# A change to a kernel

A Trainium2 kernel in Tile for eight cores. Each change is traced through the code before it is run; then its result is given, and at the end why.

## The inputs

From the reference program:

~~~python
kernel_name = 'mk_prb_d1_jaxref_r8_7717f1'
~~~

The reference program's inputs, by name, type and shape, before any split over the cores:

~~~text
L0_attn_hidden_states: bfloat16 [2, 512, 256]
L0_attn_q_w: bfloat16 [256, 2048]
L0_attn_k_w: bfloat16 [256, 2048]
L0_attn_v_w: bfloat16 [256, 2048]
L0_attn_q_conv_w: bfloat16 [2048, 4]
L0_attn_k_conv_w: bfloat16 [2048, 4]
L0_attn_v_conv_w: bfloat16 [2048, 4]
L0_attn_f_w1: bfloat16 [256, 128]
L0_attn_f_w2: bfloat16 [128, 2048]
L0_attn_b_w: bfloat16 [256, 16]
L0_attn_A_log: bfloat16 [16]
L0_attn_dt_bias: bfloat16 [2048]
L0_attn_g_w1: bfloat16 [256, 128]
L0_attn_g_w2: bfloat16 [128, 2048]
L0_attn_g_b2: bfloat16 [2048]
L0_attn_o_norm_w: bfloat16 [128]
L0_attn_o_w: bfloat16 [2048, 256]
L0_ffn_SU_ug: bfloat16 [256]
L0_ffn_SU_dp: bfloat16 [1024]
L0_ffn_Wscale_ug: bfloat16 [2048]
L0_ffn_Wscale_dp: bfloat16 [256]
L0_ffn_W_up: bfloat16 [1024, 256]
L0_ffn_W_gate: bfloat16 [1024, 256]
L0_ffn_W_down: bfloat16 [256, 1024]
~~~

## The kernel

This version passes the check below.

~~~python
import contextlib
import numpy as np
import ml_dtypes
from concourse import mybir
import concourse.bass as bass
F32 = mybir.dt.float32
BF = mybir.dt.bfloat16
U16 = mybir.dt.uint16
ACT = mybir.ActivationFunctionType
ALU = mybir.AluOpType
GRP = ("core_b", "hbm")
P = 128
def input_shard_spec():
    col = (None, GRP)
    row = (GRP, None)
    a = "L0_attn_"
    f = "L0_ffn_"
    return {
        a + "hidden_states": ("core_a", None, None),
        a + "q_w": col, a + "k_w": col, a + "v_w": col,
        a + "q_conv_w": row, a + "k_conv_w": row, a + "v_conv_w": row,
        a + "f_w2": col, a + "g_w2": col, a + "b_w": col,
        a + "A_log": (GRP,), a + "dt_bias": (GRP,), a + "g_b2": (GRP,),
        a + "o_w": row,
        f + "SU_dp": (GRP,), f + "W_up": row, f + "W_gate": row,
    }
def _hadamard(n):
    h = np.ones((1, 1))
    while h.shape[0] < n:
        h = np.block([[h, h], [h, -h]])
    return h
def _consts():
    t = np.arange(P)
    segs = []
    for l in range(7):
        b = 1 << l
        up = (t // b) % 2 == 1
        ref = t // (2 * b) * 2 * b + b - 1
        m = np.zeros((P, P))
        for i in range(P):
            if up[i]:
                m[ref[i] + 1:i + 1, i] = 1
            elif l:
                m[i + 1:ref[i] + 1, i] = 1
            else:
                m[i, i] = 1
        segs.append(m)
    segs.append(np.triu(np.ones((P, P))))
    segs.append(np.tril(np.ones((P, P)), -1))
    seg = np.concatenate(segs, 1)
    r, c = t[:, None] % 32, np.arange(32)[None]
    masks = []
    for l in range(5):
        b = 1 << l
        masks.append((r // (2 * b) == c // (2 * b)) & ((r // b) % 2 == 1) & ((c // b) % 2 == 0))
    am = np.concatenate(masks, 1)
    pm = np.concatenate([(r // (2 << l) == c // (2 << l)) & ((c >> l) % 2 == 1) & ((r >> l) % 2 == 0) for l in range(5)] + [r == c], 1)
    eye32 = (r == c)
    had = _hadamard(256).reshape(2, P, 256).transpose(1, 0, 2).reshape(P, 512)
    main = np.concatenate([np.eye(P), eye32, am, had, np.eye(P) * 0.25], 1).astype(ml_dtypes.bfloat16)
    return main, seg.astype(ml_dtypes.bfloat16), pm.astype(np.uint16), np.repeat(_hadamard(4), P, 0).astype(np.float32)
def kernel(tc, ins, outs):
    nc = tc.nc
    A = {k[len("L0_attn_"):]: v for k, v in ins.items() if k.startswith("L0_attn_")}
    Fn = {k[len("L0_ffn_"):]: v for k, v in ins.items() if k.startswith("L0_ffn_")}
    out = outs[0]
    c_main, c_seg, c_pm, c_sgn = _consts()
    d_main = nc.inline_tensor(c_main, name="c_main")
    d_seg = nc.inline_tensor(c_seg, name="c_seg")
    d_pm = nc.inline_tensor(c_pm, name="c_pm")
    d_sgn = nc.inline_tensor(c_sgn, name="c_sgn")
    V, S, G, T = nc.vector, nc.scalar, nc.gpsimd, nc.tensor
    with tc.sbuf_pool(name="one", bufs=1) as one, tc.sbuf_pool(name="rot", bufs=2) as rot, \
            tc.sbuf_pool(name="ebuf", bufs=12) as ebuf, tc.sbuf_pool(name="kbuf", bufs=4) as kbuf, \
            tc.psum_pool(name="pe", bufs=2) as ppe, tc.psum_pool(name="plv", bufs=2) as plv, \
            tc.psum_pool(name="pmm", bufs=2) as pmm, tc.psum_pool(name="pblk", bufs=2) as pblk:
        share = {"base": "wd", "ev1": "diak", "ev2": "diaq", "ev3": "diav", "kq610": "wk", "kq611": "wq", "kq612": "wv", "kq613": "wup",
                 "et61": "prek"}
        def sb(name, shape, dt=BF):
            return one.tile(shape, dt, name=name, tag=share.get(name, name))
        def ptile(kind, shape=(P, 512), dt=F32, name="ps"):
            pool, tag = {"ep": (ppe, "ep"), "lv": (plv, "lv"), "mm": (pmm, "mm"), "blk": (pblk, "blk")}[kind]
            return pool.tile(list(shape), dt, name=name, tag=tag)
        def bc(ap, shape):
            return ap.broadcast_to(shape)
        def flat(ap):
            return ap.rearrange("p a b -> p (a b)")
        groups = {}
        def act(group, **kw):
            i = S.activation(**kw)
            groups.setdefault(group, []).append(getattr(i, "ins", i))
            return i
        def behind(*names):
            st = contextlib.ExitStack()
            for n in names:
                for i in groups.get(n, []):
                    st.enter_context(tc.issue_after(i))
            return st
        pl = S.preload_act_table_set("sqrt_and_others")
        groups["pls"] = [getattr(pl, "ins", pl)]
        x = sb("x", [P, 4, 256])
        xv = A["hidden_states"][0].rearrange("(t p) d -> p t d", p=P)
        nc.sync.dma_start(out=x[:, 0:2], in_=xv[:, 0:2])
        nc.sync.dma_start(out=x[:, 2:4], in_=xv[:, 2:4])
        cm = sb("cm", [P, c_main.shape[1]])
        nc.sync.dma_start(out=cm[:], in_=d_main[:, :])
        ident, eye32 = cm[:, 0:128], cm[:, 128:160]
        amask = cm[:, 160:320].rearrange("p (l j) -> p l j", l=5)
        had = cm[:, 320:832].rearrange("p (k d) -> p k d", k=2)
        identq = cm[:, 832:960]
        wup = sb("wup", [P, 2, 2, 256])
        nc.sync.dma_start(out=wup[:, 0], in_=Fn["W_up"].rearrange("(t p) d -> p t d", p=P))
        nc.sync.dma_start(out=wup[:, 1], in_=Fn["W_gate"].rearrange("(t p) d -> p t d", p=P))
        cw, W = {}, {}
        def load_w(n):
            W[n] = sb("w" + n, [P, 2, 512])
            nc.sync.dma_start(out=W[n][:], in_=A[n + "_w"].rearrange("(k p) n -> p k n", p=P))
        def load_cw(n):
            cw[n] = sb("cw" + n, [P, 4, 4])
            nc.sync.dma_start(out=cw[n][:], in_=A[n + "_conv_w"].rearrange("(h p) t -> p h t", p=P))
        fw1 = sb("fw1", [P, 2, 128])
        nc.sync.dma_start(out=fw1[:], in_=A["f_w1"].rearrange("(k p) n -> p k n", p=P))
        load_cw("k")
        load_w("k")
        fw2 = sb("fw2", [P, 512])
        nc.sync.dma_start(out=fw2[:], in_=A["f_w2"][:, :])
        dtb = sb("dtb", [1, 512])
        nc.sync.dma_start(out=dtb[:], in_=A["dt_bias"][:].rearrange("(o n) -> o n", o=1))
        load_cw("q")
        load_w("q")
        seg = sb("seg", [P, 9, 128])
        nc.sync.dma_start(out=seg[:], in_=d_seg[:, :].rearrange("p (l t) -> p l t", l=9))
        pm = sb("pm", [P, 6, 32], U16)
        nc.sync.dma_start(out=pm[:], in_=d_pm[:, :].rearrange("p (l j) -> p l j", l=6))
        load_cw("v")
        load_w("v")
        pid = nc.sync.partition_id()
        s_idx = pid % 4
        wsc = sb("wsc", [P, 2, 2])
        for ug in range(2):
            nc.sync.dma_start(out=wsc[:, ug], in_=Fn["Wscale_ug"][bass.ds(s_idx * 256 + ug * 1024, 256)].rearrange("(t p) -> p t", p=P))
        sgn = sb("sgn", [P, 4], F32)
        nc.sync.dma_start(out=sgn[:], in_=d_sgn[bass.ds(s_idx * 128, 128), :])
        wd = sb("wd", [P, 2, 1024])
        nc.sync.dma_start(out=wd[:], in_=Fn["W_down"].rearrange("(t p) i -> p t i", p=P))
        ow = sb("ow", [P, 4, 256])
        nc.sync.dma_start(out=ow[:], in_=A["o_w"].rearrange("(h p) d -> p h d", p=P))
        epsln = sb("epsln", [P, 1], F32)
        G.memset(epsln[:], 1e-5)
        su = sb("su", [P, 2])
        G.dma_start(out=su[:], in_=Fn["SU_ug"][:].rearrange("(k p) -> p k", p=P))
        onesr = sb("onesr", [1, P])
        G.memset(onesr[:], 1.0)
        pre = {n: sb(f"pre{n}", [P, 4, 516]) for n in "kqv"}
        for n in "kqv":
            G.memset(pre[n][:, :, 0:3], 0.0)
        ones = sb("ones", [P, 1])
        G.memset(ones[:], 1.0)
        alog = sb("alog", [P, 4])
        G.dma_start(out=alog[:], in_=A["A_log"][:].rearrange("(o n) -> o n", o=1).broadcast_to([P, 4]))
        bw = sb("bw", [P, 2, 4])
        G.dma_start(out=bw[:], in_=A["b_w"].rearrange("(k p) n -> p k n", p=P))
        gw1 = sb("gw1", [P, 2, 128])
        G.dma_start(out=gw1[:], in_=A["g_w1"].rearrange("(k p) n -> p k n", p=P))
        gw2 = sb("gw2", [P, 512])
        G.dma_start(out=gw2[:], in_=A["g_w2"][:, :])
        gb2 = sb("gb2", [P, 4])
        G.dma_start(out=gb2[:], in_=A["g_b2"][:].rearrange("(h p) -> p h", p=P))
        wdp = sb("wdp", [P, 2])
        G.dma_start(out=wdp[:], in_=Fn["Wscale_dp"][:].rearrange("(k p) -> p k", p=P))
        sudp = sb("sudp", [P, 2])
        G.dma_start(out=sudp[:], in_=Fn["SU_dp"][:].rearrange("(k p) -> p k", p=P))
        onw = sb("onw", [P, 1])
        G.dma_start(out=onw[:], in_=A["o_norm_w"][:].rearrange("(p o) -> p o", o=1))
        phalf = sb("phalf", [P, 8], F32)
        G.memset(phalf[:], 0.5)
        RB = [sb(f"RB{g}", [P, 8, 128]) for g in range(2)]
        PF = [sb(f"PF{g}", [P, 8, 128]) for g in range(2)]
        T64 = [sb(f"T64{g}", [64, 8, 64]) for g in range(2)]
        Pc = [sb(f"Pc{g}", [P, 8, 32]) for g in range(2)]
        for g in range(2):
            G.memset(Pc[g][:], 0.0)
            G.memset(RB[g][:], 0.0)
            G.memset(T64[g][:], 0.0)
            G.memset(PF[g][:], 0.0)
        xnT = sb("xnT", [P, 2, 512])
        st = sb("st", [P, 4, 6], F32)
        mv = sb("mv", [P, 4, 2], F32)
        rstd = sb("rstd", [P, 4], F32)
        xn = sb("xn", [P, 4, 256])
        for t in range(4):
            V.bn_stats(out=st[:, t], in_=x[:, t])
            V.bn_aggr(out=mv[:, t], in_=st[:, t])
        with behind("pls"):
            act("sqrt", out=rstd[:], in_=mv[:, :, 1], func=ACT.Sqrt, bias=epsln[:, 0:1])
        V.reciprocal(out=rstd[:], in_=rstd[:])
        for t in range(4):
            V.tensor_scalar(out=xn[:, t], in0=x[:, t], scalar1=mv[:, t, 0:1], scalar2=rstd[:, t:t + 1], op0=ALU.subtract, op1=ALU.mult)
        for k in range(2):
            tp = ptile("mm", dt=BF)
            for t in range(4):
                T.transpose(tp[:, t * 128:t * 128 + 128], xn[:, t, k * 128:k * 128 + 128], ident)
            if k:
                S.activation(out=xnT[:, k], in_=tp[:], func=ACT.Copy)
            else:
                V.tensor_copy(xnT[:, k], tp[:])
        wT = sb("wT", [P, 2, 2, 256])
        for ug in range(2):
            tp = ptile("blk", dt=BF)
            for k in range(2):
                for t in range(2):
                    T.transpose(tp[:, k * 256 + t * 128:k * 256 + t * 128 + 128], wup[:, ug, t, k * 128:k * 128 + 128], ident)
            S.activation(out=wT[:, :, ug], in_=tp[:].rearrange("p (k i) -> p k i", k=2), func=ACT.Copy)
        wp = sb("wp", [P, 2, 512])
        suh = sb("suh", [P, 2], F32)
        V.tensor_scalar(out=suh[:], in0=su[:], scalar1=1.0 / 16, scalar2=None, op0=ALU.mult)
        for m in range(2):
            ps = ptile("blk")
            for k in range(2):
                T.matmul(ps[:], lhsT=had[:, k, m * 128:m * 128 + 128], rhs=wT[:, k].rearrange("p u i -> p (u i)"), start=k == 0, stop=k == 1)
            S.activation(out=wp[:, m], in_=ps[:], func=ACT.Copy, scale=suh[:, m:m + 1])
        h1T = sb("h1T", [P, 512])
        ps = ptile("mm")
        for k in range(2):
            T.matmul(ps[:], lhsT=fw1[:, k], rhs=xnT[:, k], start=k == 0, stop=k == 1)
        V.tensor_copy(h1T[:], ps[:])
        spl = [sb(f"spl{c}", [P, 512]) for c in range(4)]
        with behind("sqrt"):
            for c in range(4):
                ps = ptile("ep" if c < 2 else "lv")
                T.matmul(ps[:], lhsT=h1T[:, c * 128:c * 128 + 128], rhs=fw2[:], start=True, stop=False)
                T.matmul(ps[:], lhsT=onesr[:], rhs=dtb[:], start=False, stop=True)
                act("softplus", out=spl[c][:], in_=ps[:], func=ACT.Softplus)
        dia = {n: sb(f"dia{n}", [P, 4, 4, 128]) for n in "kqv"}
        kT = [[sb(f"kT{g}{h}", [P, 256]) for h in range(4)] for g in range(2)]
        qT = [[sb(f"qT{g}{h}", [P, 256]) for h in range(4)] for g in range(2)]
        def mkdiag(n, h):
            V.tensor_tensor(out=dia[n][:, h], in0=bc(ident.unsqueeze(1), [P, 4, 128]), in1=bc(cw[n][:, h].unsqueeze(2), [P, 4, 128]), op=ALU.mult)
        def proj(n, h, g):
            ps = ptile("blk", (P, 256))
            for k in range(2):
                T.matmul(ps[:], lhsT=W[n][:, k, h * 128:h * 128 + 128], rhs=xnT[:, k, g * 256:g * 256 + 256], start=k == 0, stop=k == 1)
            if g == 0 and n == "k":
                V.tensor_copy(pre[n][:, h, 3 + 256 * g:259 + 256 * g], ps[:])
            else:
                S.activation(out=pre[n][:, h, 3 + 256 * g:259 + 256 * g], in_=ps[:], func=ACT.Copy)
        def conv(n, h, g, group):
            ps = ptile("lv" if g == 0 else "blk", (P, 256))
            for t in range(4):
                T.matmul(ps[:], lhsT=dia[n][:, h, t], rhs=pre[n][:, h, 256 * g + t:256 * g + t + 256], start=t == 0, stop=t == 3)
            dst = (kT if n == "k" else qT)[g][h]
            th = rot.tile([P, 256], BF, name="th", tag="th")
            act(group, out=th[:], in_=ps[:], func=ACT.Tanh, scale=0.5)
            V.scalar_tensor_tensor(out=dst[:], in0=th[:], scalar=1.0, in1=ps[:], op0=ALU.add, op1=ALU.mult)
        jobs = [(n, h) for h in range(4) for n in "kq"]
        def qk(g, group):
            for j in range(len(jobs) + 2):
                if j < len(jobs):
                    if g == 0:
                        mkdiag(*jobs[j])
                    proj(*jobs[j], g)
                if j >= 2:
                    conv(*jobs[j - 2], g, group)
        bet = sb("bet", [P, 16], F32)
        with behind("softplus"):
            qk(0, "siluA")
            ps = ptile("mm", (P, 16))
            for c in range(4):
                for k in range(2):
                    T.matmul(ps[:, c * 4:c * 4 + 4], lhsT=xnT[:, k, c * 128:c * 128 + 128], rhs=bw[:, k], start=k == 0, stop=k == 1)
            act("siluA", out=bet[:], in_=ps[:], func=ACT.Tanh, scale=0.5)
        V.tensor_scalar(out=bet[:], in0=bet[:], scalar1=0.5, scalar2=0.5, op0=ALU.mult, op1=ALU.add)
        nA = sb("nA", [P, 4], F32)
        ssq = [sb(f"ssq{g}", [P, 16], F32) for g in range(2)]
        bp = [sb(f"bp{g}", [P, 8], F32) for g in range(2)]
        nbp = [sb(f"nbp{g}", [P, 8], F32) for g in range(2)]
        irk = [sb(f"irk{g}", [P, 8], F32) for g in range(2)]
        weps = [sb(f"weps{g}", [P, 8], F32) for g in range(2)]
        Mb = [sb(f"Mb{g}", [P, 5, 8, 32]) for g in range(2)]
        def norms(g):
            for j, src, eng in ((0, kT, V), (1, qT, G)):
                ssp = ptile("mm", (P, 8))
                for h in range(4):
                    sq = rot.tile([P, 256], BF, name="sq", tag="sq%d" % j)
                    eng.tensor_tensor(out=sq[:], in0=src[g][h][:], in1=src[g][h][:], op=ALU.mult)
                    for c in range(2):
                        T.matmul(ssp[:, c * 4 + h:c * 4 + h + 1], lhsT=sq[:, c * 128:c * 128 + 128], rhs=ones[:], start=True, stop=True)
                V.tensor_scalar(out=ssq[g][:, j * 8:j * 8 + 8], in0=ssp[:], scalar1=4e-6, scalar2=None, op0=ALU.add)
                if j == 0:
                    V.reciprocal(out=bp[g][:], in_=ssq[g][:, 0:8])
                    V.tensor_tensor(out=bp[g][:], in0=bp[g][:], in1=bet[:, g * 8:g * 8 + 8], op=ALU.mult)
                    for l in range(5):
                        G.tensor_tensor(out=Mb[g][:, l], in0=bc(amask[:, l].unsqueeze(1), [P, 8, 32]), in1=bc(bp[g][:].unsqueeze(2), [P, 8, 32]), op=ALU.mult)
            G.tensor_scalar(out=nbp[g][:], in0=bp[g][:], scalar1=-1.0, scalar2=None, op0=ALU.mult)
            G.tensor_tensor(out=irk[g][:], in0=ssq[g][:, 0:8], in1=phalf[:], op=ALU.pow)
            G.tensor_scalar(out=weps[g][:], in0=ssq[g][:, 8:16], scalar1=1e-5 * 128, scalar2=None, op0=ALU.mult)
        kend = [sb(f"kend{g}", [P, 8, 128]) for g in range(2)]
        KQ6 = {}
        ET6 = {}
        def prep(g):
            exg = f"exp{g}"
            Al = [sb(f"A{g}{l}", [P, 8, 32]) for l in range(5)]
            def decay(h, sl, et):
                n = len(sl)
                ep = ptile("ep", (P, 2, n, 128))
                for c in range(2):
                    T.matmul(ep[:, c].rearrange("p l t -> p (l t)"), lhsT=spl[2 * g + c][:, h * 128:h * 128 + 128], rhs=seg[:, sl[0]:sl[0] + n].rearrange("p l t -> p (l t)"), start=True, stop=True)
                act(exg, out=et if sl[0] == 6 else et[:], in_=ep[:], func=ACT.Exp, scale=nA[:, h:h + 1])
            ET6[g] = sb(f"et6{g}", [P, 4, 2, 2, 128])
            ets = {}
            for sl in ((0, 1), (2, 3), (4, 5), (6, 7)):
                if sl[0] == 4:
                    yield
                for h in range(4):
                    ets[h, sl] = ET6[g][:, h] if sl[0] == 6 else ebuf.tile([P, 2, 2, 128], BF, name="et", tag="et")
                    decay(h, sl, ets[h, sl])
            for h in range(4):
                ets[h] = rot.tile([P, 2, 1, 128], BF, name="ete", tag="ete%d" % h)
                decay(h, (8,), ets[h])
            yield
            def scaled(h, sl):
                et = ets[h, sl]
                kq = kbuf.tile([P, 2, 2, 2, 128], BF, name="kq", tag="kq")
                for j, src in ((0, kT), (1, qT)):
                    s3 = src[g][h][:].rearrange("p (c o t) -> p c o t", c=2, o=1)
                    V.tensor_tensor(out=kq[:, j], in0=et[:], in1=bc(s3, [P, 2, 2, 128]), op=ALU.mult)
                return et, kq
            def take(l, ps):
                V.tensor_tensor(out=Al[l][:], in0=ps[:, :, 0:32], in1=Mb[g][:, l], op=ALU.mult)
                V.copy_predicated(Pc[g][:], bc(pm[:, l].unsqueeze(1), [P, 8, 32]), ps[:, :, 32:64])
            def blk(m):
                return slice(32 * m, 32 * m + 32)
            l0 = ptile("lv", (P, 8, 64))
            l1 = ptile("lv", (P, 8, 64))
            for h in range(4):
                et, kq = scaled(h, (0, 1))
                for c in range(2):
                    u = c * 4 + h
                    for m in range(4):
                        T.matmul(l0[blk(m), u, 0:32], lhsT=kq[:, 0, c, 0, blk(m)], rhs=kT[g][h][:, c * 128 + 32 * m:c * 128 + 32 * m + 32], start=True, stop=True, tile_position=(0, 32 * m))
                    for m in range(4):
                        T.matmul(l0[blk(m), u, 32:64], lhsT=kT[g][h][:, c * 128 + 32 * m:c * 128 + 32 * m + 32], rhs=kq[:, 1, c, 0, blk(m)], start=True, stop=True, tile_position=(0, 32 * m))
                    for m in range(4):
                        T.matmul(l1[blk(m), u], lhsT=kq[:, 0, c, 1, blk(m)], rhs=kq[:, :, c, 1, blk(m)], start=True, stop=True, tile_position=(0, 32 * m))
            take(0, l0)
            take(1, l1)
            def inverse_step(l, Tc, Rc):
                x1 = ptile("mm", (P, 8, 32))
                for u in range(8):
                    for m in range(4):
                        T.matmul(x1[blk(m), u], lhsT=Al[l][blk(m), u], rhs=Rc[blk(m), u], start=True, stop=True, tile_position=(32 * m, 32 * m))
                x1s = rot.tile([P, 8, 32], BF, name="x1s", tag="x1s")
                S.activation(out=x1s[:], in_=x1[:], func=ACT.Copy)
                d = ptile("mm", (P, 8, 32))
                for u in range(8):
                    for m in range(4):
                        T.matmul(d[blk(m), u], lhsT=x1s[blk(m), u], rhs=Tc[blk(m), u], start=True, stop=True, tile_position=(32 * m, 32 * m))
                Tn = sb(f"T{g}{l}", [P, 8, 32])
                V.tensor_tensor(out=Tn[:], in0=Tc[:], in1=d[:], op=ALU.subtract)
                Rn = sb(f"R{g}{l}", [P, 8, 32])
                V.transpose(out=flat(Rn[:]), in_=flat(Tn[:]))
                return Tn, Rn
            Tc = sb(f"T{g}0", [P, 8, 32])
            V.tensor_tensor(out=Tc[:], in0=bc(eye32.unsqueeze(1), [P, 8, 32]), in1=Al[0][:], op=ALU.subtract)
            Rc = sb(f"R{g}0", [P, 8, 32])
            V.transpose(out=flat(Rc[:]), in_=flat(Tc[:]))
            Tc, Rc = inverse_step(1, Tc, Rc)
            yield
            lv = [ptile("lv", (P, 8, 64)) for _ in range(2)]
            for h in range(4):
                et, kq = scaled(h, (2, 3))
                for c in range(2):
                    for i in range(2):
                        for m in range(4):
                            T.matmul(lv[i][blk(m), c * 4 + h], lhsT=kq[:, 0, c, i, blk(m)], rhs=kq[:, :, c, i, blk(m)], start=True, stop=True, tile_position=(0, 32 * m))
            for i in range(2):
                take(2 + i, lv[i])
                Tc, Rc = inverse_step(2 + i, Tc, Rc)
            yield
            l4 = ptile("lv", (P, 8, 64))
            l5 = ptile("lv", (P, 2, 8, 32))
            for h in range(4):
                et, kq = scaled(h, (4, 5))
                for c in range(2):
                    u = c * 4 + h
                    for m in range(4):
                        T.matmul(l4[blk(m), u], lhsT=kq[:, 0, c, 0, blk(m)], rhs=kq[:, :, c, 0, blk(m)], start=True, stop=True, tile_position=(0, 32 * m))
                    for p in range(2):
                        lo, hi = slice(64 * p, 64 * p + 32), slice(64 * p + 32, 64 * p + 64)
                        T.matmul(l5[lo, 0, u], lhsT=kq[:, 0, c, 1, lo], rhs=kq[:, 1, c, 1, hi], start=True, stop=True, tile_position=(0, 64 * p))
                        T.matmul(l5[hi, 0, u], lhsT=kq[:, 0, c, 1, hi], rhs=kq[:, 0, c, 1, lo], start=True, stop=True, tile_position=(0, 64 * p + 32))
                    for m in range(4):
                        tk = slice(c * 128 + 32 * m, c * 128 + 32 * m + 32)
                        T.matmul(l5[blk(m), 1, u], lhsT=kT[g][h][:, tk], rhs=qT[g][h][:, tk], start=True, stop=True, tile_position=(0, 32 * m))
            take(4, l4)
            Tc, Rc = inverse_step(4, Tc, Rc)
            A5 = sb(f"A5{g}", [P, 8, 32])
            V.tensor_copy(A5[:], l5[:, 0])
            V.copy_predicated(Pc[g][:], bc(pm[:, 5].unsqueeze(1), [P, 8, 32]), l5[:, 1])
            yield
            l6 = ptile("lv", (P, 8, 64))
            for h in range(4):
                et = ets[h, (6, 7)]
                KQ6[g, h] = kq = sb(f"kq6{g}{h}", [P, 2, 2, 2, 128])
                k3 = kT[g][h][:].rearrange("p (c o t) -> p c o t", c=2, o=1)
                q3 = qT[g][h][:].rearrange("p (c t) -> p c t", c=2)
                V.tensor_tensor(out=kq[:, 0], in0=et, in1=bc(k3, [P, 2, 2, 128]), op=ALU.mult)
                V.tensor_tensor(out=kq[:, 1, :, 0, 64:128], in0=et[:, :, 0, 64:128], in1=q3[:, :, 64:128], op=ALU.mult)
                G.tensor_tensor(out=kq[:, 1, :, 1], in0=et[:, :, 1], in1=q3, op=ALU.mult)
                for c in range(2):
                    u = c * 4 + h
                    T.matmul(l6[64:128, u], lhsT=kq[:, 0, c, 0, 64:128], rhs=kq[:, 0, c, 0, 0:64], start=True, stop=True, tile_position=(0, 64))
                    T.matmul(l6[0:64, u], lhsT=kq[:, 0, c, 0, 0:64], rhs=kq[:, 1, c, 0, 64:128], start=True, stop=True, tile_position=(0, 0))
            Rb = sb(f"Rb{g}", [P, 8, 32])
            V.tensor_tensor(out=Rb[:], in0=Rc[:], in1=bc(bp[g][:].unsqueeze(2), [P, 8, 32]), op=ALU.mult)
            x5 = ptile("mm", (P, 8, 32))
            for u in range(8):
                for p in range(2):
                    lo, hi = slice(64 * p, 64 * p + 32), slice(64 * p + 32, 64 * p + 64)
                    T.matmul(x5[lo, u], lhsT=A5[hi, u], rhs=Rb[hi, u], start=True, stop=True, tile_position=(64 * p + 32, 64 * p))
                    T.matmul(x5[hi, u], lhsT=A5[hi, u], rhs=Rb[hi, u], start=True, stop=True, tile_position=(64 * p + 32, 64 * p + 32))
            x5s = rot.tile([P, 8, 32], BF, name="x1s", tag="x1s")
            S.activation(out=x5s[:], in_=x5[:], func=ACT.Copy)
            for m in (2, 3, 0, 1):
                (V if m > 1 else G).tensor_copy(RB[g][blk(m), :, blk(m)], Rb[blk(m)])
            for m in range(2):
                S.activation(out=T64[g][blk(m), :, blk(m)], in_=Tc[blk(m)], func=ACT.Copy)
            d5 = ptile("mm", (P, 8, 32))
            for u in range(8):
                for p in range(2):
                    lo, hi = slice(64 * p, 64 * p + 32), slice(64 * p + 32, 64 * p + 64)
                    T.matmul(d5[lo, u], lhsT=Tc[lo, u], rhs=x5s[lo, u], start=True, stop=True, tile_position=(64 * p, 64 * p))
                    T.matmul(d5[hi, u], lhsT=x5s[lo, u], rhs=Tc[lo, u], start=True, stop=True, tile_position=(64 * p, 64 * p + 32))
            A6 = sb(f"A6{g}", [P, 8, 64])
            V.tensor_copy(A6[64:128], l6[64:128])
            for p in (1, 0):
                lo, hi = slice(64 * p, 64 * p + 32), slice(64 * p + 32, 64 * p + 64)
                V.tensor_tensor(out=RB[g][lo, :, hi], in0=d5[lo], in1=bc(nbp[g][lo].unsqueeze(2), [32, 8, 32]), op=ALU.mult)
            S.activation(out=T64[g][32:64, :, 0:32], in_=d5[32:64], func=ACT.Copy, scale=-1.0)
            x6 = ptile("lv", (P, 8, 64))
            for u in range(8):
                T.matmul(x6[0:64, u], lhsT=A6[64:128, u], rhs=RB[g][64:128, u, 64:128], start=True, stop=True, tile_position=(64, 0))
            x6s = sb(f"x6s{g}", [64, 8, 64])
            S.activation(out=x6s[:], in_=x6[0:64], func=ACT.Copy)
            d6 = ptile("lv", (P, 8, 64))
            for u in range(8):
                T.matmul(d6[0:64, u], lhsT=T64[g][0:64, u], rhs=x6s[:, u], start=True, stop=True, tile_position=(0, 0))
            V.tensor_tensor(out=RB[g][0:64, :, 64:128], in0=d6[0:64], in1=bc(nbp[g][0:64].unsqueeze(2), [64, 8, 64]), op=ALU.mult)
            S.activation(out=PF[g][0:64, :, 64:128], in_=l6[0:64], func=ACT.Copy)
            for m in range(4):
                G.tensor_copy(PF[g][blk(m), :, blk(m)], Pc[g][blk(m)])
            for p in range(2):
                lo, hi = slice(64 * p, 64 * p + 32), slice(64 * p + 32, 64 * p + 64)
                G.tensor_copy(PF[g][lo, :, hi], A5[lo])
            ke = []
            for h in range(4):
                et = ets[h]
                k_ = rot.tile([P, 2, 128], BF, name="ke", tag="ke%d" % h)
                G.tensor_tensor(out=k_[:], in0=et[:, :, 0], in1=kT[g][h][:].rearrange("p (c t) -> p c t", c=2), op=ALU.mult)
                ke.append(k_)
            for c in range(2):
                tp = ptile("mm", (P, 4, 128), BF)
                for h in range(4):
                    T.transpose(tp[:, h], ke[h][:, c], ident)
                S.activation(out=kend[g][:, c * 4:c * 4 + 4], in_=tp[:], func=ACT.Copy)
            yield
        norms(0)
        with behind("softplus"):
            act("nA", out=nA[:], in_=alog[:], func=ACT.Exp)
            V.tensor_scalar(out=nA[:], in0=nA[:], scalar1=-1.0, scalar2=None, op0=ALU.mult)
        p0 = prep(0)
        with behind("softplus"):
            next(p0)
            qk(1, "half1")
            next(p0)
            for _ in range(4):
                next(p0)
            norms(1)
            p1 = prep(1)
            next(p1)
            next(p1)
        wscf = sb("wscf", [P, 2, 2], F32)
        G.tensor_copy(wscf[:], wsc[:])
        hgb = sb("hgb", [P, 4], F32)
        G.tensor_scalar(out=hgb[:], in0=gb2[:], scalar1=0.5, scalar2=None, op0=ALU.mult)
        vv = [sb(f"vv{c}", [P, 512]) for c in range(4)]
        vp = [sb(f"vp{c}", [P, 4, 128]) for c in range(4)]
        gat = sb("gat", [P, 4, 512])
        gmT = sb("gmT", [P, 512])
        hT = sb("hT", [P, 2, 512])
        for h in range(4):
            mkdiag("v", h)
        def vconv(c):
            ps = ptile("blk")
            for h in range(4):
                for t in range(4):
                    T.matmul(ps[:, h * 128:h * 128 + 128], lhsT=pre["v"][:, h, c * 128 + t:c * 128 + t + 128], rhs=dia["v"][:, h, t], start=t == 0, stop=t == 3)
            act("siluB", out=vv[c][:], in_=ps[:], func=ACT.Silu)
            g, cc = c // 2, c % 2
            G.tensor_tensor(out=vp[c][:], in0=vv[c][:].rearrange("p (h v) -> p h v", h=4), in1=bc(irk[g][:, cc * 4:cc * 4 + 4].unsqueeze(2), [P, 4, 128]), op=ALU.mult)
        for g in range(2):
            for h in range(4):
                proj("v", h, g)
        ps = ptile("blk")
        for k in range(2):
            T.matmul(ps[:], lhsT=gw1[:, k], rhs=xnT[:, k], start=k == 0, stop=k == 1)
        S.activation(out=gmT[:], in_=ps[:], func=ACT.Copy)
        with behind("softplus"):
            for h in range(4):
                ps = ptile("blk")
                T.matmul(ps[:], lhsT=gw2[:, h * 128:h * 128 + 128], rhs=gmT[:], start=True, stop=True)
                act("siluB", out=gat[:, h], in_=ps[:], func=ACT.Tanh, scale=0.5, bias=hgb[:, h:h + 1])
        with behind("softplus"):
            next(p1)
        with behind("exp0", "exp1", "nA", "siluA", "half1"):
            for c in range(4):
                vconv(c)
            for t in range(2):
                sg = rot.tile([P, 512], BF, name="sg", tag="sg")
                ps = ptile("blk")
                for m in range(2):
                    T.matmul(ps[:], lhsT=wp[:, m, 256 + t * 128:256 + t * 128 + 128], rhs=xnT[:, m], start=m == 0, stop=m == 1)
                act("siluB", out=sg[:], in_=ps[:], func=ACT.Silu, scale=wscf[:, 1, t:t + 1])
                ps = ptile("blk")
                for m in range(2):
                    T.matmul(ps[:], lhsT=wp[:, m, t * 128:t * 128 + 128], rhs=xnT[:, m], start=m == 0, stop=m == 1)
                V.scalar_tensor_tensor(out=hT[:, t], in0=ps[:], scalar=wscf[:, 0, t:t + 1], in1=sg[:], op0=ALU.mult, op1=ALU.mult)
        with behind("siluB"):
            pl = S.preload_act_table_set("natural_log_exp_and_others")
            groups["pl1"] = [getattr(pl, "ins", pl)]
        state = [None]
        us = {}
        rs = {0: (vp[0], None)}
        def scan_res(c):
            g, cc = c // 2, c % 2
            Sb = state[0]
            r = rot.tile([P, 4, 128], BF, name="r", tag="r")
            rs[c] = r, Sb
            if c < 3:
                dd[c] = sb(f"dd{c}", [P, 4, 128])
                G.tensor_tensor(out=dd[c][:], in0=bc(ident.unsqueeze(1), [P, 4, 128]), in1=bc(ET6[g][:, :, cc, 1, 127:128], [P, 4, 128]), op=ALU.mult)
            ps = ptile("mm")
            for h in range(4):
                T.matmul(ps[:, h * 128:h * 128 + 128], lhsT=KQ6[g, h][:, 0, cc, 1], rhs=Sb[:, h], start=True, stop=True)
            V.tensor_tensor(out=r[:], in0=vp[c][:], in1=ps[:].rearrange("p (h v) -> p h v", h=4), op=ALU.subtract)
        dd = {}
        def scan_state(c):
            g, cc = c // 2, c % 2
            r, Sb = rs[c]
            ps = ptile("mm")
            for h in range(4):
                T.matmul(ps[:, h * 128:h * 128 + 128], lhsT=RB[g][:, cc * 4 + h], rhs=r[:, h], start=True, stop=True)
            u = sb(f"u{c}", [P, 4, 128])
            S.activation(out=flat(u[:]), in_=ps[:], func=ACT.Copy)
            us[c] = u, Sb
            if c < 3:
                ps = ptile("mm")
                for h in range(4):
                    if c:
                        T.matmul(ps[:, h * 128:h * 128 + 128], lhsT=dd[c][:, h], rhs=Sb[:, h], start=True, stop=False)
                    T.matmul(ps[:, h * 128:h * 128 + 128], lhsT=kend[g][:, cc * 4 + h], rhs=u[:, h], start=c == 0, stop=True)
                Sn = sb(f"S{c}", [P, 4, 128])
                S.activation(out=flat(Sn[:]), in_=ps[:], func=ACT.Copy)
                state[0] = Sn
        ev = [sb(f"ev{c}", [P, 8, 256]) for c in range(4)]
        base = sb("base", [P, 4, 256], F32)
        def scan_out(c):
            g, cc = c // 2, c % 2
            u, Sb = us[c]
            po = ptile("blk", (P, 4, 128))
            for h in range(4):
                if c:
                    T.matmul(po[:, h], lhsT=Sb[:, h], rhs=KQ6[g, h][:, 1, cc, 1], start=True, stop=False)
                T.matmul(po[:, h], lhsT=u[:, h], rhs=PF[g][:, cc * 4 + h], start=c == 0, stop=True)
            sq = rot.tile([P, 4, 128], BF, name="osq", tag="osq")
            S.activation(out=flat(sq[:]), in_=flat(po[:]), func=ACT.Square)
            og = rot.tile([P, 4, 128], BF, name="og", tag="og")
            V.scalar_tensor_tensor(out=og[:], in0=gat[:, :, c * 128:c * 128 + 128], scalar=1.0, in1=po[:], op0=ALU.add, op1=ALU.mult)
            pn = ptile("mm", (P, 4))
            for h in range(4):
                T.matmul(pn[:, h:h + 1], lhsT=sq[:, h], rhs=ones[:], start=True, stop=True)
            fac = rot.tile([P, 4], F32, name="fac", tag="fac")
            V.scalar_tensor_tensor(out=fac[:], in0=pn[:], scalar=1.0 / 128, in1=weps[g][:, cc * 4:cc * 4 + 4], op0=ALU.mult, op1=ALU.add)
            S.activation(out=fac[:], in_=fac[:], func=ACT.Ln)
            S.activation(out=fac[:], in_=fac[:], func=ACT.Exp, scale=-0.5)
            y = sb(f"y{c}", [P, 256])
            acc = base[:, c]
            for hh in range(2):
                py = ptile("blk", (P, 2, 256))
                for i in range(2):
                    h = 2 * hh + i
                    T.matmul(py[:, i], lhsT=og[:, h], rhs=owp[:, h], start=True, stop=True)
                for i in range(2):
                    h = 2 * hh + i
                    nx = y if h == 3 else rot.tile([P, 256], F32, name="acc", tag="acc")
                    V.scalar_tensor_tensor(out=nx[:], in0=py[:, i], scalar=fac[:, h:h + 1], in1=acc, op0=ALU.mult, op1=ALU.add)
                    acc = nx[:]
            with tc.collective(replica_groups=[list(range(8))], shared_outs=[ev[c][:]], sems=1) as cc_:
                (recv,) = cc_.sems
                cc_.remote_dma_broadcast_einops(ev[c][:], y[:], remote_sem=recv, repeat="R p f -> S p R f")
                cc_.wait_inc(recv, 16, acquire=[ev[c][:]])
        def final(c):
            for b in range(2):
                ps = ptile("lv", (P, 256))
                for r in range(4):
                    T.matmul(ps[:], lhsT=ident, rhs=ev[c][:, b * 4 + r], start=r == 0, stop=r == 3)
                fo = rot.tile([P, 256], BF, name="fo", tag="fo%d" % b)
                if b:
                    V.tensor_copy(fo[:], ps[:])
                else:
                    S.activation(out=fo[:], in_=ps[:], func=ACT.Copy)
                (nc.sync if b else S).dma_start(out=out[b, c * 128:c * 128 + 128, :], in_=fo[:])
        def late(fn, *a):
            with behind("siluB", "pl1"):
                return fn(*a)
        scan_state(0)
        swd = sb("swd", [P, 4, 2], F32)
        G.tensor_tensor(out=swd[:], in0=bc(sgn[:].unsqueeze(2), [P, 4, 2]), in1=bc(wdp[:].unsqueeze(1), [P, 4, 2]), op=ALU.mult)
        dg = sb("dg", [P, 4, 2, 128])
        for s in range(4):
            G.tensor_tensor(out=dg[:, s], in0=bc(ident.unsqueeze(1), [P, 2, 128]), in1=bc(swd[:, s].unsqueeze(2), [P, 2, 128]), op=ALU.mult)
        ps = ptile("blk")
        for a in range(2):
            for o in range(2):
                j = a * 256 + o * 128
                for s in range(4):
                    T.matmul(ps[:, j:j + 128], lhsT=wd[:, o, s * 256 + a * 128:s * 256 + a * 128 + 128], rhs=dg[:, s, o], start=s == 0, stop=s == 3)
        vT = sb("vT", [P, 2, 256])
        S.activation(out=flat(vT[:]), in_=ps[:], func=ACT.Copy)
        ps = ptile("blk")
        for m in range(2):
            for a in range(2):
                T.matmul(ps[:, m * 256:m * 256 + 256], lhsT=had[:, a, m * 128:m * 128 + 128], rhs=vT[:, a], start=a == 0, stop=a == 1)
        gd = sb("gd", [P, 2, 256])
        sudh = sb("sudh", [P, 2], F32)
        V.tensor_scalar(out=sudh[:], in0=sudp[:], scalar1=1.0 / 32, scalar2=None, op0=ALU.mult)
        for m in range(2):
            V.tensor_scalar(out=gd[:, m], in0=ps[:, m * 256:m * 256 + 256], scalar1=sudh[:, m:m + 1], scalar2=None, op0=ALU.mult)
        owp = sb("owp", [P, 4, 256])
        onwf = sb("onwf", [P, 1], F32)
        V.tensor_scalar(out=onwf[:], in0=onw[:], scalar1=0.5, scalar2=None, op0=ALU.mult)
        V.tensor_scalar(out=owp[:].rearrange("p h d -> p (h d)"), in0=ow[:].rearrange("p h d -> p (h d)"), scalar1=onwf[:, 0:1], scalar2=None, op0=ALU.mult)
        for c in range(4):
            py = ptile("blk", (P, 256))
            for t in range(2):
                T.matmul(py[:], lhsT=hT[:, t, c * 128:c * 128 + 128], rhs=gd[:, t], start=t == 0, stop=False)
            T.matmul(py[:], lhsT=identq, rhs=x[:, c], start=False, stop=True)
            S.activation(out=base[:, c], in_=py[:], func=ACT.Copy)
        scan_res(1)
        late(next, p1)
        scan_state(1)
        late(next, p1)
        late(scan_out, 0)
        late(next, p1)
        scan_res(2)
        late(scan_out, 1)
        late(next, p1, None)
        scan_state(2)
        scan_res(3)
        scan_state(3)
        late(scan_out, 2)
        late(scan_out, 3)
        for c in range(4):
            final(c)
~~~

## The check

Each version is built for the chip and then run in the instruction-level simulator with its race detector on. The run must end, and the outputs must be finite and agree with the reference within bounds. A version can fail by a data race, a semaphore race, a deadlock, NaN or inf, wrong values, a read of memory that it has not written, or a refusal by the build. The simulator fills memory that was never written with NaN and refuses most reads of bytes that still belong to an earlier tile. Tile gives a tile its slot at its first write; tiles of one tag take their slots in the order in which the code first writes them, while other ready work may be reordered; a deadlock over slots is found when the kernel is built.

## Change 1, to the kernel above

~~~diff
--- before.py
+++ after.py
@@ -74,7 +74,7 @@
             tc.sbuf_pool(name="ebuf", bufs=12) as ebuf, tc.sbuf_pool(name="kbuf", bufs=4) as kbuf, \
             tc.psum_pool(name="pe", bufs=2) as ppe, tc.psum_pool(name="plv", bufs=2) as plv, \
             tc.psum_pool(name="pmm", bufs=2) as pmm, tc.psum_pool(name="pblk", bufs=2) as pblk:
-        share = {"base": "wd", "ev1": "diak", "ev2": "diaq", "ev3": "diav", "kq610": "wk", "kq611": "wq", "kq612": "wv", "kq613": "wup",
+        share = {"gs": "h1T", "mt": "fw2", "r3": "gw2", "kd": "gmT", "u3": "spl0", "S2": "spl1", "u2": "spl2", "base": "wd", "ev1": "diak", "ev2": "diaq", "ev3": "diav", "kq610": "wk", "kq611": "wq", "kq612": "wv", "kq613": "wup",
                  "et61": "prek"}
         def sb(name, shape, dt=BF):
             return one.tile(shape, dt, name=name, tag=share.get(name, name))
@@ -211,14 +211,6 @@
                 for t in range(2):
                     T.transpose(tp[:, k * 256 + t * 128:k * 256 + t * 128 + 128], wup[:, ug, t, k * 128:k * 128 + 128], ident)
             S.activation(out=wT[:, :, ug], in_=tp[:].rearrange("p (k i) -> p k i", k=2), func=ACT.Copy)
-        wp = sb("wp", [P, 2, 512])
-        suh = sb("suh", [P, 2], F32)
-        V.tensor_scalar(out=suh[:], in0=su[:], scalar1=1.0 / 16, scalar2=None, op0=ALU.mult)
-        for m in range(2):
-            ps = ptile("blk")
-            for k in range(2):
-                T.matmul(ps[:], lhsT=had[:, k, m * 128:m * 128 + 128], rhs=wT[:, k].rearrange("p u i -> p (u i)"), start=k == 0, stop=k == 1)
-            S.activation(out=wp[:, m], in_=ps[:], func=ACT.Copy, scale=suh[:, m:m + 1])
         h1T = sb("h1T", [P, 512])
         ps = ptile("mm")
         for k in range(2):
@@ -271,6 +263,14 @@
             act("siluA", out=bet[:], in_=ps[:], func=ACT.Tanh, scale=0.5)
         V.tensor_scalar(out=bet[:], in0=bet[:], scalar1=0.5, scalar2=0.5, op0=ALU.mult, op1=ALU.add)
         nA = sb("nA", [P, 4], F32)
+        wp = sb("wp", [P, 2, 512])
+        suh = sb("suh", [P, 2], F32)
+        V.tensor_scalar(out=suh[:], in0=su[:], scalar1=1.0 / 16, scalar2=None, op0=ALU.mult)
+        for m in range(2):
+            ps = ptile("blk")
+            for k in range(2):
+                T.matmul(ps[:], lhsT=had[:, k, m * 128:m * 128 + 128], rhs=wT[:, k].rearrange("p u i -> p (u i)"), start=k == 0, stop=k == 1)
+            S.activation(out=wp[:, m], in_=ps[:], func=ACT.Copy, scale=suh[:, m:m + 1])
         ssq = [sb(f"ssq{g}", [P, 16], F32) for g in range(2)]
         bp = [sb(f"bp{g}", [P, 8], F32) for g in range(2)]
         nbp = [sb(f"nbp{g}", [P, 8], F32) for g in range(2)]
@@ -292,10 +292,12 @@
                     for l in range(5):
                         G.tensor_tensor(out=Mb[g][:, l], in0=bc(amask[:, l].unsqueeze(1), [P, 8, 32]), in1=bc(bp[g][:].unsqueeze(2), [P, 8, 32]), op=ALU.mult)
             G.tensor_scalar(out=nbp[g][:], in0=bp[g][:], scalar1=-1.0, scalar2=None, op0=ALU.mult)
-            G.tensor_tensor(out=irk[g][:], in0=ssq[g][:, 0:8], in1=phalf[:], op=ALU.pow)
+            G.tensor_scalar(out=irk[g][:], in0=ssq[g][:, 0:8], scalar1=0.25, scalar2=None, op0=ALU.mult)
+            G.tensor_tensor(out=irk[g][:], in0=irk[g][:], in1=phalf[:], op=ALU.pow)
             G.tensor_scalar(out=weps[g][:], in0=ssq[g][:, 8:16], scalar1=1e-5 * 128, scalar2=None, op0=ALU.mult)
         kend = [sb(f"kend{g}", [P, 8, 128]) for g in range(2)]
         KQ6 = {}
+        KE = {}
         ET6 = {}
         def prep(g):
             exg = f"exp{g}"
@@ -411,6 +413,19 @@
                     u = c * 4 + h
                     T.matmul(l6[64:128, u], lhsT=kq[:, 0, c, 0, 64:128], rhs=kq[:, 0, c, 0, 0:64], start=True, stop=True, tile_position=(0, 64))
                     T.matmul(l6[0:64, u], lhsT=kq[:, 0, c, 0, 0:64], rhs=kq[:, 1, c, 0, 64:128], start=True, stop=True, tile_position=(0, 0))
+            ke = []
+            for h in range(4):
+                et = ets[h]
+                k_ = sb(f"ke{g}{h}", [P, 2, 128])
+                G.tensor_tensor(out=k_[:], in0=et[:, :, 0], in1=kT[g][h][:].rearrange("p (c t) -> p c t", c=2), op=ALU.mult)
+                ke.append(k_)
+            for c in range(2):
+                tp = ptile("mm", (P, 4, 128), BF)
+                for h in range(4):
+                    T.transpose(tp[:, h], ke[h][:, c], ident)
+                S.activation(out=kend[g][:, c * 4:c * 4 + 4], in_=tp[:], func=ACT.Copy)
+            KE[g] = ke
+            yield
             Rb = sb(f"Rb{g}", [P, 8, 32])
             V.tensor_tensor(out=Rb[:], in0=Rc[:], in1=bc(bp[g][:].unsqueeze(2), [P, 8, 32]), op=ALU.mult)
             x5 = ptile("mm", (P, 8, 32))
@@ -437,12 +452,12 @@
                 lo, hi = slice(64 * p, 64 * p + 32), slice(64 * p + 32, 64 * p + 64)
                 V.tensor_tensor(out=RB[g][lo, :, hi], in0=d5[lo], in1=bc(nbp[g][lo].unsqueeze(2), [32, 8, 32]), op=ALU.mult)
             S.activation(out=T64[g][32:64, :, 0:32], in_=d5[32:64], func=ACT.Copy, scale=-1.0)
-            x6 = ptile("lv", (P, 8, 64))
+            x6 = ptile("mm", (P, 8, 64))
             for u in range(8):
                 T.matmul(x6[0:64, u], lhsT=A6[64:128, u], rhs=RB[g][64:128, u, 64:128], start=True, stop=True, tile_position=(64, 0))
             x6s = sb(f"x6s{g}", [64, 8, 64])
             S.activation(out=x6s[:], in_=x6[0:64], func=ACT.Copy)
-            d6 = ptile("lv", (P, 8, 64))
+            d6 = ptile("mm", (P, 8, 64))
             for u in range(8):
                 T.matmul(d6[0:64, u], lhsT=T64[g][0:64, u], rhs=x6s[:, u], start=True, stop=True, tile_position=(0, 0))
             V.tensor_tensor(out=RB[g][0:64, :, 64:128], in0=d6[0:64], in1=bc(nbp[g][0:64].unsqueeze(2), [64, 8, 64]), op=ALU.mult)
@@ -452,17 +467,6 @@
             for p in range(2):
                 lo, hi = slice(64 * p, 64 * p + 32), slice(64 * p + 32, 64 * p + 64)
                 G.tensor_copy(PF[g][lo, :, hi], A5[lo])
-            ke = []
-            for h in range(4):
-                et = ets[h]
-                k_ = rot.tile([P, 2, 128], BF, name="ke", tag="ke%d" % h)
-                G.tensor_tensor(out=k_[:], in0=et[:, :, 0], in1=kT[g][h][:].rearrange("p (c t) -> p c t", c=2), op=ALU.mult)
-                ke.append(k_)
-            for c in range(2):
-                tp = ptile("mm", (P, 4, 128), BF)
-                for h in range(4):
-                    T.transpose(tp[:, h], ke[h][:, c], ident)
-                S.activation(out=kend[g][:, c * 4:c * 4 + 4], in_=tp[:], func=ACT.Copy)
             yield
         norms(0)
         with behind("softplus"):
@@ -473,7 +477,7 @@
             next(p0)
             qk(1, "half1")
             next(p0)
-            for _ in range(4):
+            for _ in range(5):
                 next(p0)
             norms(1)
             p1 = prep(1)
@@ -481,9 +485,12 @@
             next(p1)
         wscf = sb("wscf", [P, 2, 2], F32)
         G.tensor_copy(wscf[:], wsc[:])
+        wsch = sb("wsch", [P, 2], F32)
+        G.tensor_scalar(out=wsch[:], in0=wscf[:, 1], scalar1=0.5, scalar2=None, op0=ALU.mult)
+        wscu = sb("wscu", [P, 2], F32)
+        G.tensor_tensor(out=wscu[:], in0=wscf[:, 0], in1=wsch[:], op=ALU.mult)
         hgb = sb("hgb", [P, 4], F32)
         G.tensor_scalar(out=hgb[:], in0=gb2[:], scalar1=0.5, scalar2=None, op0=ALU.mult)
-        vv = [sb(f"vv{c}", [P, 512]) for c in range(4)]
         vp = [sb(f"vp{c}", [P, 4, 128]) for c in range(4)]
         gat = sb("gat", [P, 4, 512])
         gmT = sb("gmT", [P, 512])
@@ -495,9 +502,12 @@
             for h in range(4):
                 for t in range(4):
                     T.matmul(ps[:, h * 128:h * 128 + 128], lhsT=pre["v"][:, h, c * 128 + t:c * 128 + t + 128], rhs=dia["v"][:, h, t], start=t == 0, stop=t == 3)
-            act("siluB", out=vv[c][:], in_=ps[:], func=ACT.Silu)
+            th = rot.tile([P, 512], BF, name="thv", tag="thv")
+            act("tanh", out=th[:], in_=ps[:], func=ACT.Tanh, scale=0.5)
+            v2 = rot.tile([P, 512], BF, name="v2", tag="v2")
+            V.scalar_tensor_tensor(out=v2[:], in0=th[:], scalar=1.0, in1=ps[:], op0=ALU.add, op1=ALU.mult)
             g, cc = c // 2, c % 2
-            G.tensor_tensor(out=vp[c][:], in0=vv[c][:].rearrange("p (h v) -> p h v", h=4), in1=bc(irk[g][:, cc * 4:cc * 4 + 4].unsqueeze(2), [P, 4, 128]), op=ALU.mult)
+            G.tensor_tensor(out=vp[c][:], in0=v2[:].rearrange("p (h v) -> p h v", h=4), in1=bc(irk[g][:, cc * 4:cc * 4 + 4].unsqueeze(2), [P, 4, 128]), op=ALU.mult)
         for g in range(2):
             for h in range(4):
                 proj("v", h, g)
@@ -509,23 +519,30 @@
             for h in range(4):
                 ps = ptile("blk")
                 T.matmul(ps[:], lhsT=gw2[:, h * 128:h * 128 + 128], rhs=gmT[:], start=True, stop=True)
-                act("siluB", out=gat[:, h], in_=ps[:], func=ACT.Tanh, scale=0.5, bias=hgb[:, h:h + 1])
+                act("tanh", out=gat[:, h], in_=ps[:], func=ACT.Tanh, scale=0.5, bias=hgb[:, h:h + 1])
         with behind("softplus"):
             next(p1)
-        with behind("exp0", "exp1", "nA", "siluA", "half1"):
-            for c in range(4):
+        with behind("softplus"):
+            for c in range(2):
                 vconv(c)
+        def ffn_up():
             for t in range(2):
                 sg = rot.tile([P, 512], BF, name="sg", tag="sg")
+                th = rot.tile([P, 512], BF, name="thv", tag="thv")
                 ps = ptile("blk")
                 for m in range(2):
                     T.matmul(ps[:], lhsT=wp[:, m, 256 + t * 128:256 + t * 128 + 128], rhs=xnT[:, m], start=m == 0, stop=m == 1)
-                act("siluB", out=sg[:], in_=ps[:], func=ACT.Silu, scale=wscf[:, 1, t:t + 1])
+                act("tanh", out=th[:], in_=ps[:], func=ACT.Tanh, scale=wsch[:, t:t + 1])
+                V.scalar_tensor_tensor(out=sg[:], in0=th[:], scalar=1.0, in1=ps[:], op0=ALU.add, op1=ALU.mult)
                 ps = ptile("blk")
                 for m in range(2):
                     T.matmul(ps[:], lhsT=wp[:, m, t * 128:t * 128 + 128], rhs=xnT[:, m], start=m == 0, stop=m == 1)
-                V.scalar_tensor_tensor(out=hT[:, t], in0=ps[:], scalar=wscf[:, 0, t:t + 1], in1=sg[:], op0=ALU.mult, op1=ALU.mult)
-        with behind("siluB"):
+                V.scalar_tensor_tensor(out=hT[:, t], in0=ps[:], scalar=wscu[:, t:t + 1], in1=sg[:], op0=ALU.mult, op1=ALU.mult)
+        with behind("softplus"):
+            ffn_up()
+            for c in range(2, 4):
+                vconv(c)
+        with behind("tanh", "siluA", "half1"):
             pl = S.preload_act_table_set("natural_log_exp_and_others")
             groups["pl1"] = [getattr(pl, "ins", pl)]
         state = [None]
@@ -562,6 +579,38 @@
                 Sn = sb(f"S{c}", [P, 4, 128])
                 S.activation(out=flat(Sn[:]), in_=ps[:], func=ACT.Copy)
                 state[0] = Sn
+        pair = {}
+        def pair_left():
+            ps = ptile("blk")
+            for h in range(4):
+                T.matmul(ps[:, h * 128:h * 128 + 128], lhsT=KQ6[1, h][:, 0, 1, 1], rhs=KE[1][h][:, 0], start=True, stop=True)
+            gs = sb("gs", [P, 4, 128])
+            S.activation(out=flat(gs[:]), in_=ps[:], func=ACT.Copy)
+            kd = sb("kd", [P, 4, 128])
+            for h in range(4):
+                G.tensor_scalar(out=kd[:, h], in0=KQ6[1, h][:, 0, 1, 1], scalar1=ET6[1][:, h, 0, 1, 127:128], scalar2=None, op0=ALU.mult)
+            pair["g"], pair["kd"] = gs, kd
+        def pair_res():
+            Sb = state[0]
+            ps = ptile("blk")
+            for h in range(4):
+                T.matmul(ps[:, h * 128:h * 128 + 128], lhsT=pair["kd"][:, h], rhs=Sb[:, h], start=True, stop=True)
+            r = sb("r3", [P, 4, 128])
+            V.tensor_tensor(out=r[:], in0=vp[3][:], in1=ps[:].rearrange("p (h v) -> p h v", h=4), op=ALU.subtract)
+            pair["r"] = r
+        def pair_state():
+            ps = ptile("lv")
+            for h in range(4):
+                T.matmul(ps[:, h * 128:h * 128 + 128], lhsT=pair["g"][:, h], rhs=RB[1][:, 4 + h], start=True, stop=True)
+            mt = sb("mt", [P, 4, 128])
+            V.tensor_scalar(out=flat(mt[:]), in0=ps[:], scalar1=-1.0, scalar2=None, op0=ALU.mult)
+            ps = ptile("lv")
+            for h in range(4):
+                T.matmul(ps[:, h * 128:h * 128 + 128], lhsT=RB[1][:, 4 + h], rhs=pair["r"][:, h], start=True, stop=False)
+                T.matmul(ps[:, h * 128:h * 128 + 128], lhsT=mt[:, h], rhs=us[2][0][:, h], start=False, stop=True)
+            u = sb("u3", [P, 4, 128])
+            S.activation(out=flat(u[:]), in_=ps[:], func=ACT.Copy)
+            us[3] = u, state[0]
         ev = [sb(f"ev{c}", [P, 8, 256]) for c in range(4)]
         base = sb("base", [P, 4, 256], F32)
         def scan_out(c):
@@ -586,7 +635,7 @@
             y = sb(f"y{c}", [P, 256])
             acc = base[:, c]
             for hh in range(2):
-                py = ptile("blk", (P, 2, 256))
+                py = ptile("ep", (P, 2, 256))
                 for i in range(2):
                     h = 2 * hh + i
                     T.matmul(py[:, i], lhsT=og[:, h], rhs=owp[:, h], start=True, stop=True)
@@ -611,7 +660,7 @@
                     S.activation(out=fo[:], in_=ps[:], func=ACT.Copy)
                 (nc.sync if b else S).dma_start(out=out[b, c * 128:c * 128 + 128, :], in_=fo[:])
         def late(fn, *a):
-            with behind("siluB", "pl1"):
+            with behind("pl1"):
                 return fn(*a)
         scan_state(0)
         swd = sb("swd", [P, 4, 2], F32)
@@ -647,17 +696,18 @@
             T.matmul(py[:], lhsT=identq, rhs=x[:, c], start=False, stop=True)
             S.activation(out=base[:, c], in_=py[:], func=ACT.Copy)
         scan_res(1)
-        late(next, p1)
+        next(p1)
         scan_state(1)
-        late(next, p1)
+        next(p1)
         late(scan_out, 0)
-        late(next, p1)
+        next(p1)
+        pair_left()
         scan_res(2)
+        pair_res()
         late(scan_out, 1)
-        late(next, p1, None)
+        next(p1, None)
         scan_state(2)
-        scan_res(3)
-        scan_state(3)
+        pair_state()
         late(scan_out, 2)
         late(scan_out, 3)
         for c in range(4):
~~~

### Trace

1. The diff in order.
 - `share`: seven new names reuse seven old tags of the `bufs=1` pool.
 - The `wp`/`suh` block moves below `bet`; it uses "blk" PSUM.
 - `norms`: `irk` becomes sqrt(0.25·ssq) in two Pool steps.
 - `prep`: the `ke`/`kend` block moves up, to tags `ke{g}{h}`, and is kept in `KE`; one `yield` is added; `x6`, `d6` go from "lv" to "mm".
 - The p0 loop runs 5 times.
 - `wsch`, `wscu` are added and `vv` goes.
 - `vconv`, `ffn_up` use Tanh in place of Silu, with rotating `thv`, `v2`.
 - The preload follows "tanh","siluA","half1".
 - `pair_left`, `pair_res`, `pair_state` replace `scan_res(3)`, `scan_state(3)`.
 - `py` moves to "ep"; `late` waits only on "pl1"; the p1 calls lose `late`.

2. Do the shared slots fit? `h1T`, `fw2`, `gw2`, `gmT`, `spl0`..`spl2` are [P,512] bf16, 1024 B. `gs`, `mt`, `r3`, `kd`, `u3`, `S2`, `u2` are [P,4,128] bf16, also 1024 B. Sizes match.

3. Does any new tenant write before the old one's last reader in code order? `h1T` and `fw2` end at the four `spl` matmuls. `gw2` and `gmT` end at the `gat` matmuls. `spl0`, `spl1` end at the decays of p0, `spl2` at the decays of p1, all issued by p1's second `next`. The new writes lie in `pair_left` and later. No old reader depends on a new tenant, so each release can happen and no slot cycle forms.

4. Space. `ke` was 4 tags × 2 × 512 B and is now 8 × 512 B: equal. `vv` frees 4 × 1024 B; `thv` and `v2` take 2 × 2 × 1024 B: equal. `u2`, `u3`, `S2` lose their own 3072 B, and `wsch`, `wscu` are a few bytes. The total falls.

5. Generator counts. `prep` now yields at: levels 4-5 of the decays (1), end of decays (2), `inverse_step(1)` (3), levels 2-3 (4), level 4 and `A5` (5), `KE` (6), end (7). p0: one, one, then five, giving 7, so `RB[0]`, `PF[0]` are finished before `norms(1)`. p1: two, then one under "softplus", then `next(p1)` three times gives 6, then `next(p1, None)` gives 7. `KE[1]` and `KQ6[1,h]` exist at 6, before `pair_left`; `RB[1]` is complete at 7, before `scan_state(2)` and `pair_state`.

6. Does `l6`, held over the new yield, starve "lv"? Its readers `V.tensor_copy(A6[64:128], l6[64:128])` and the `PF` copy come in part 7. Between 6 and 7 in p1 run `pair_left` and `pair_res` (blk), `scan_res(2)` (mm) and `scan_out(1)` (blk, mm, ep). None first-writes an "lv" tile. `pair_state` takes two after l6's readers. No cycle.

7. "mm" order in part 7: x5, d5, x6, d6 over two slots. x6 needs x5 freed, by the `x5s` copy; d6 needs d5 or x6 freed, by the RB and T64 writes or by the `x6s` copy, all before d6 in code. x6 is [P,8,64] fp32, 2048 B, one bank. `py` in "ep" is [P,2,256] fp32, 2048 B, and the decays that used ep finished long before.

8. Moved `wp`: its inputs `had`, `wT`, `su` are all written earlier; its first reader is `ffn_up`. The "blk" tiles before it are the `proj` ones, each drained by a copy.

9. Algebra of `vconv`: `v2` = (tanh(x/2)+1)·x = 2·silu(x). `irk` = sqrt(ssq/4) = sqrt(ssq)/2, and its only reader is `vconv`. The product equals the old one. The in-place Pool step depends on the one before; Tile tracks that edge.

10. Algebra of `ffn_up`: with z = s_g·ps, silu(z) = z(1+tanh(z/2))/2. `wsch` = s_g/2 is the Tanh scale, `sg` = (1+tanh)·ps, `wscu` = s_up·s_g/2. `hT` = up·s_up·silu(z). Each `scalar_tensor_tensor` has one PSUM tensor input. Correct.

11. Algebra of the pair. The old r3 was vp3 − K3ᵀS2, with S2 = dd2·S1 + kend·u2. `kd` scales K3 by `ET6[1][:, h, 0, 1, 127:128]`, the factor that `dd[2]` uses for g=1, cc=0, per partition. `pair_res` runs while `state[0]` is S1, set by `scan_state(1)`: r = vp3 − kdᵀS1. `gs` [t3,t2] = K3ᵀ·ke, with `KE[1][h][:, 0]` for chunk 2. `mt` = −gsᵀ·RB, [t2,s]. Then RBᵀr + mtᵀu2 = RBᵀ(r − gs·u2), which is the old u3. `us[3]` takes `state[0]` = S2 after `scan_state(2)`, as `scan_out(3)` needs.

12. Accumulation flags: in `pair_state` each h starts then stops before the next h. The next start clears the bank's bits, but by the Trainium skill's PSUM page not its data, and the earlier column group is finished. Closed.

13. First reads: `kq[:, 0]` is written whole by the V multiply, so `[:, 0, 1, 1]` is defined. `k_[:]` is written whole; `r3`, `gs`, `kd` for h = 0, 1, 3 cover 512 columns. `dd[2]` is still made, as `scan_res(2)` has c < 3. `rs[3]` has no reader left.

14. Is `kd` legal? Pool `tensor_scalar` takes a bf16 [P,1] scalar from SBUF. The VectorE page of the Trainium skill allows a [P,1] operand at its own dtype; for Pool it does not say. No printed line refuses it, though other pointer scalars here are fp32. This remains a small build risk. No Pool instruction added touches PSUM.

15. Activation tables: p1's decays are no longer ordered before the preload of "natural_log_exp_and_others". A late Exp is still right, because that set has exp and, by the Trainium skill's ScalarE page, the back end places a load before each activation that needs one. `groups.get` tolerates a missing name, and edges only point to earlier instructions, so no loop arises.

16. Collectives: the `sems=1` block, `wait_inc(recv, 16, ...)` and the `ev` tags are untouched, and `diav`'s readers in `vconv` still precede `ev3`.

17. Weighing: the riskiest new access is `u2`, `S2`, `u3` reusing the `spl` slots, closed by all decays being issued by p1's second `next`; next is the bf16 pointer scalar on Pool. The algebra and the yield counts hold, so the forecast is a pass, with a build refusal as the main remainder.

Verdict before the run: it passes the check (chance of passing: 84 in 100).

### Result

The version passed the check.

## Why change 1 passed

A near version was refused by the build:

~~~text
AssertionError: tensor_scalar on nc.gpsimd: op0=mult and op1=pow must each be one of bypass, add, subtract, mult, max, min, is_equal, is_gt, is_ge, is_le, is_lt, the Pool engine's TENSOR_SCALAR op set (neuron-cc: NCC_IXCG966 "Instruction engine check failed (Pool)"; a bit-vector op pair is a Vector-engine-only form there, NCC_IBIR766). not_equal and the bit-vector ops run on nc.vector.tensor_scalar; divide, pow, mod and abs_max on neither engine's tensor_scalar
~~~

From that version to this one:

~~~diff
--- before.py
+++ after.py
@@ -75,5 +75,5 @@
             tc.psum_pool(name="pe", bufs=2) as ppe, tc.psum_pool(name="plv", bufs=2) as plv, \
             tc.psum_pool(name="pmm", bufs=2) as pmm, tc.psum_pool(name="pblk", bufs=2) as pblk:
-        share = {"base": "wd", "ev1": "diak", "ev2": "diaq", "ev3": "diav", "kq610": "wk", "kq611": "wq", "kq612": "wv", "kq613": "wup",
+        share = {"gs": "h1T", "mt": "fw2", "r3": "gw2", "kd": "gmT", "u3": "spl0", "S2": "spl1", "u2": "spl2", "base": "wd", "ev1": "diak", "ev2": "diaq", "ev3": "diav", "kq610": "wk", "kq611": "wq", "kq612": "wv", "kq613": "wup",
                  "et61": "prek"}
         def sb(name, shape, dt=BF):
@@ -173,4 +173,6 @@
         onw = sb("onw", [P, 1])
         G.dma_start(out=onw[:], in_=A["o_norm_w"][:].rearrange("(p o) -> p o", o=1))
+        phalf = sb("phalf", [P, 8], F32)
+        G.memset(phalf[:], 0.5)
         RB = [sb(f"RB{g}", [P, 8, 128]) for g in range(2)]
         PF = [sb(f"PF{g}", [P, 8, 128]) for g in range(2)]
@@ -291,5 +293,6 @@
                         G.tensor_tensor(out=Mb[g][:, l], in0=bc(amask[:, l].unsqueeze(1), [P, 8, 32]), in1=bc(bp[g][:].unsqueeze(2), [P, 8, 32]), op=ALU.mult)
             G.tensor_scalar(out=nbp[g][:], in0=bp[g][:], scalar1=-1.0, scalar2=None, op0=ALU.mult)
-            G.tensor_scalar(out=irk[g][:], in0=ssq[g][:, 0:8], scalar1=0.25, scalar2=0.5, op0=ALU.mult, op1=ALU.pow)
+            G.tensor_scalar(out=irk[g][:], in0=ssq[g][:, 0:8], scalar1=0.25, scalar2=None, op0=ALU.mult)
+            G.tensor_tensor(out=irk[g][:], in0=irk[g][:], in1=phalf[:], op=ALU.pow)
             G.tensor_scalar(out=weps[g][:], in0=ssq[g][:, 8:16], scalar1=1e-5 * 128, scalar2=None, op0=ALU.mult)
         kend = [sb(f"kend{g}", [P, 8, 128]) for g in range(2)]
@@ -698,6 +701,6 @@
         next(p1)
         late(scan_out, 0)
+        next(p1)
         pair_left()
-        next(p1)
         scan_res(2)
         pair_res()
~~~

The place where it could most easily have broken is `norms`. `vconv` now forms `(tanh(x/2)+1)·x`, twice the silu, so `irk` must become sqrt(0.25·ssq). This version takes it in two Pool steps: `G.tensor_scalar(... scalar1=0.25, scalar2=None, op0=ALU.mult)`, then `G.tensor_tensor(... in1=phalf[:], op=ALU.pow)`. `phalf` is written whole by `G.memset(phalf[:], 0.5)`.

The near version put both into one instruction, `op0=ALU.mult, op1=ALU.pow`. The build's message names that pair. By its rule, `tensor_scalar` on Pool takes no pow, and neither does Vector's. The rule comes from the message. The build's passing this version shows that the `tensor_tensor` form of pow is accepted on Pool.

The second place is the driver's order. `pair_left` reads `KQ6[1, h]` and `KE[1]`, which `prep(1)` sets just before its sixth yield. Five `next(p1)` calls come before `late(scan_out, 0)`, and the sixth now stands before `pair_left()`. The near version called `pair_left()` after five, where the lookup `KQ6[1, h]` would find no entry; the build's refusal came first, so that is not run.

The algebra of the pair holds: RBᵀ(r − gs·u2) is the old chunk-3 result.

On a chip. No chip run of this version is shown, and a pass in the simulator leaves that open.

The trace in hindsight. The forecast was right. Step 5 decided most: seven yields, with `KE[1]` set before `pair_left`. Step 9 recounted the factor 2 against sqrt(ssq)/2 correctly, but did not test whether pow is legal in each Pool form, which is where the near version fell.

Step 8 is false in "The "blk" tiles before it are the `proj` ones": the two `wT` transpose tiles use "blk" too, drained by `S.activation`.

Step 13 is false in "for h = 0, 1, 3 cover 512 columns": those three heads cover 384; the loops run h = 0 to 3, which cover 512.

The result settles step 14's doubt as far as the build and simulator go: the bf16 pointer scalar in `kd` on Pool is accepted. No step rested on left-out lines.

To carry over. When a constant is folded into a Pool power, check that the op is allowed in that instruction form, since pow builds in `tensor_tensor` but not in `tensor_scalar`. When a helper reads what a generator stores, count the `next` calls before it.
